# A change to a kernel

A Trainium2 kernel in raw Bass. Each change is traced through the code before it is run; then its result is given, and at the end why.

## The inputs

The reference program's inputs, by name, type and shape:

~~~text
x: float32 [64, 128, 256]
ctx_1024: float32 [64, 128, 256]
L0_xattn_igate_w: float32 [8, 768]
L0_xattn_igate_b: float32 [8]
L0_xattn_fgate_w: float32 [8, 768]
L0_xattn_fgate_b: float32 [8]
L0_xattn_ln_scale: float32 [256]
L0_ffn_w1: float32 [1024, 256]
L0_ffn_conv_w: float32 [1024, 1, 3]
L0_ffn_conv_b: float32 [1024]
L0_ffn_w2: float32 [256, 1024]
~~~

## The kernel

This version passes the check below. Parts that the changes do not touch are left out, as marked.

~~~python
from contextlib import ExitStack
import concourse.bass as bass
from concourse import mybir
ALU = mybir.AluOpType
ACT = mybir.ActivationFunctionType
AX = mybir.AxisListType
F32 = mybir.dt.float32
BF16 = mybir.dt.bfloat16
F16 = mybir.dt.float16
P = 128
HEADS = 8
SEQS = 4
MAGIC = 1.5 * 2.0 ** 23
MASKED = -1e30
LN_EPS = 1e-5
# ... lines 16 to 22 stand in the diff
    def inc(self, instruction):
        instruction.then_inc(self.sem, 1)
        self.n += 1
    def value(self):
        return self.base + self.n
    def enter(self, base):
        self.base, self.n = base, 0
# ... lines 30 to 32 left out
def build_program(nc, x, ctx_in, igate_w, igate_b, fgate_w, fgate_b, ln_scale, w1, conv_w, conv_b, w2, out):
    B, S, D = x.shape
    DH = D // HEADS
    HID = w1.shape[0]
    KC = D // P
    HC = HID // P
    GROUPS = B // SEQS
    ROWS = HEADS * SEQS
    GATES = 2 * HEADS
    TOK = SEQS * S
    PARTS = 3
    PH = PARTS * HEADS
    assert S == P and DH == 32 and TOK == 512 and HC == 8 and ROWS == 32
    with ExitStack() as stack:
        def sb(name, shape, dt):
            return stack.enter_context(nc.sbuf_tensor(name, shape, dt))
        def sem(name):
            return stack.enter_context(nc.semaphore(name))
        ident_f = sb("ident_f", [P, P], F32)
        ident_b = sb("ident_b", [P, P], BF16)
        ident_h = sb("ident_h", [P, P], F16)
# ... lines 54 to 61 stand in the diff
        w1t = sb("w1t", [P, KC, HID], F16)
        w2t = sb("w2t", [P, HC, D], F16)
        w_abs = sb("w_abs", [P, 2, HC], F32)
        w_abs1 = sb("w_abs1", [P, 2], F32)
        w_mean = sb("w_mean", [P, 2], F32)
        w_scale = sb("w_scale", [P, 2], F32)
        conv_raw = sb("conv_raw", [P, HC, 3], F32)
# ... lines 69 to 74 stand in the diff
        ve1 = sb("ve1", [P, SEQS], F32)
# ... lines 76 to 81 stand in the diff
        zmin = sb("zmin", [ROWS, S], F32)
        softp = sb("softp", [ROWS, S], F32)
        csum = sb("csum", [ROWS, S], F32)
# ... lines 85 to 91 left out
        exp_l = sb("exp_l", [2 * PH, SEQS, S], BF16)
        exp_r = sb("exp_r", [2 * PH, SEQS, HEADS, S], BF16)
        floor_t = sb("floor_t", [P, HEADS, SEQS], F32)
        decay = sb("decay", [P, 2, 2, 4 * S], F32)
        cmat = sb("cmat", [P, 2, 2, 4, S], F32)
        rowabs = sb("rowabs", [P, HEADS], F32)
        norm = sb("norm", [P, HEADS], F32)
        rnorm = sb("rnorm", [P, HEADS], F32)
        hcell = sb("hcell", [P, SEQS, D], F32)
        st2 = sb("st2", [P, SEQS, 6], F32)
# ... lines 102 to 108 stand in the diff
        mv3 = sb("mv3", [P, SEQS, 2], F32)
        ve3 = sb("ve3", [P, SEQS], F32)
        rs3 = sb("rs3", [P, SEQS], F32)
        xn3 = sb("xn3", [P, SEQS, D], F32)
# ... lines 113 to 117 left out
        xt = sb("xt", [P, 2 * KC, TOK], F16)
        hid = sb("hid", [P, HC, TOK], F32)
        absm = sb("absm", [P, 2, TOK], F32)
        mx4 = sb("mx4", [P, SEQS], F32)
        deq4 = sb("deq4", [P, SEQS], F32)
        q4 = sb("q4", [P, SEQS], F32)
        out4 = sb("out4", [P, SEQS], F32)
        q4_rows = sb("q4_rows", [P, TOK], F32)
# ... lines 126 to 133 stand in the diff
        consts = sem("consts")
        w_sum = sem("w_sum")
        w_tot = sem("w_tot")
        w_q = sem("w_q")
        w_tr = sem("w_tr")
# ... lines 139 to 144 stand in the diff
        qk_psum = sem("qk_psum")
        qk_ready = sem("qk_ready")
# ... lines 147 to 153 left out
        split_in = sem("split_in")
# ... lines 155 to 158 left out
        decayed = sem("decayed")
        scores = sem("scores")
        cmat_ready = sem("cmat_ready")
        cell_psum = sem("cell_psum")
        cell_ready = sem("cell_ready")
        stats2 = sem("stats2")
        rstd2 = sem("rstd2")
        mid_ready = sem("mid_ready")
        mid_kept = sem("mid_kept")
# ... lines 168 to 173 left out
        xt_psum = sem("xt_psum")
        xt_ready = sem("xt_ready")
        hid_psum = sem("hid_psum")
        mid_tap = sem("mid_tap")
        conv_done = sem("conv_done")
# ... lines 179 to 183 left out
        scale_rows = sem("scale_rows")
        scaled4 = sem("scaled4")
        rounded = sem("rounded")
# ... lines 187 to 189 left out
        dve_step = Count(sem("dve_step"))
        act_step = Count(sem("act_step"))
        pool_step = Count(sem("pool_step"))
# ... lines 193 to 196 left out
        def _(sp):
            def hold(s, value):
                wait_apart(sp, s, value, passed)
            sp.dma_start(gate_raw[0:HEADS, :], igate_w).then_inc(const_in, 16)
            sp.dma_start(gate_raw[HEADS:GATES, :], fgate_w).then_inc(const_in, 16)
            with nc.allow_non_contiguous_dma(reason="biases and taps, once"):
                for j, b in enumerate((igate_b, fgate_b)):
                    sp.dma_start(gate_bias[:, j:j + 1],
                                 bass.AP(b.tensor, 0, [[1, HEADS], [0, SEQS], [1, 1]])).then_inc(const_in, 16)
                sp.dma_start(conv_raw[:], conv_w.rearrange("(c p) a k -> p c (a k)", p=P)).then_inc(const_in, 16)
                sp.dma_start(conv_bias[:], conv_b.rearrange("(c p) -> p c", p=P)).then_inc(const_in, 16)
            sp.dma_start(ln_row[:], bass.AP(ln_scale.tensor, 0, [[0, P], [1, D]])).then_inc(const_in, 16)
            sp.dma_start(w_raw[:, 0, :].rearrange("p (c d) -> p c d", c=HC),
# ... lines 210 to 223 stand in the diff
                    hold(split_in, 16 * (1 + HEADS) * g)
                for kind in range(2):
                    sp.dma_start(parts_dram[kind].rearrange("a h b s -> (h b) a s"),
                                 split[kind * ROWS:(kind + 1) * ROWS]).then_inc(split_out, 16)
                hold(split_out, 32 * g + 32)
# ... lines 229 to 248 stand in the diff
            def setup():
                pe.wait_ge(consts, 1)
# ... lines 251 to 258 left out
                for w in range(2):
                    for c in range(HC * KC // 4):
# ... lines 261 to 263 left out
                        for q in range(4):
                            k = 4 * c + q
                            mm = pe.transpose(dst[:, q * P:(q + 1) * P], w_tern[:, w, k * P:(k + 1) * P], ident_h[:])
                        mm.then_inc(w_tr, 1)
# ... lines 268 to 285 stand in the diff
                    pe.wait_ge(decayed, 2 * SEQS * g)
                for c in range(2 * KC):
                    mm = pe.matmul(b_dec[:, i * GATES:(i + 1) * GATES], qk[:, i, c, :], gate_wt[:, c, :],
# ... lines 289 to 291 left out
            def turn_gates(g):
                pe.wait_ge(gates_ready, g + 1)
                for kind in range(2):
                    mm = pe.transpose(b_aux[0:ROWS, kind * S:(kind + 1) * S], gates[:, kind].rearrange("p h b -> p (h b)"),
                                      ident_f[:])
                mm.then_inc(gates_t, 1)
# ... lines 298 to 342 stand in the diff
                        k = a * KC + c
                        mm = pe.transpose(dst[:, k * S:(k + 1) * S], halves[:, i, a, c * P:(c + 1) * P], ident_h[:])
                mm.then_inc(xt_psum, 1)
# ... lines 346 to 367 stand in the diff
                    pe.wait_ge(rounded, HC * g + HC)
                    if nxt is not None:
                        pe.wait_ge(floor_done, nxt + 1)
                if i:
                    pe.wait_ge(result, SEQS * g + i)
                for c in range(HC):
# ... lines 374 to 438 stand in the diff
                act.wait_ge(act_step.sem, act_step.value())
                act.activation(softp[:], softp[:], ACT.Ln, bias=1.0).then_inc(softp_ready, 1)
            def floor_of(g):
                act.wait_ge(split_ready, g + 1)
                act.activation(floor_exp[:], floor_log[:], ACT.Exp).then_inc(floor_ready, 1)
            def keep(g, i):
                act.wait_ge(mid_ready, SEQS * g + i + 1)
                act.activation(x_mid[:, bass.ds(g * SEQS + i, 1), :].rearrange("p a d -> p (a d)"), mid[:, i, :],
                               ACT.Copy).then_inc(mid_kept, 1)
            def decays(g, i):
                for k in range(2):
# ... lines 450 to 456 stand in the diff
                act.wait_ge(deq_ready, SEQS * g + i + 1)
                act.activation(halves[:, i, 0, :], xn3[:, i, :], ACT.Copy).then_inc(high_ready, 1)
            def copy_xt(g, i):
                act.wait_ge(xt_psum, SEQS * g + i + 1)
                act.activation(xt[:, :, i * S:(i + 1) * S],
                               b_tr[:].bitcast(F16)[:, 0:2 * D].rearrange("p (c s) -> p c s", c=2 * KC),
# ... lines 463 to 526 stand in the diff
                for t in (ident_f, ident_b, ident_h):
                    pool.affine_select(out=t[:], in_=t[:], compare_op=ALU.not_equal, fill=1.0, base=0,
                                       pattern=[[-1, P]], channel_multiplier=1)
                pool.affine_select(out=mask[:], in_=mask[:], compare_op=ALU.is_ge, fill=MASKED, base=0,
# ... lines 531 to 539 stand in the diff
                return pool.tensor_tensor(rs[:, lo:lo + n], ve[:, lo:lo + n], half_neg[:, 0:n], ALU.pow)
            def rstd_x(g):
                wait_apart(pool, stats1, g + 1, passed)
                rstd(mv1, ve1, rs1, 0, SEQS).then_inc(rstd1, 1)
            def rstd_cell(g, p):
                wait_apart(pool, stats2, 2 * g + p + 1, passed)
                rstd(mv2, ve2, rs2, 2 * p, 2).then_inc(rstd2, 1)
            def norm_mid(g, p):
                wait_apart(pool, stats3, 2 * g + p + 1, passed)
                step(rstd(mv3, ve3, rs3, 2 * p, 2))
                for i in (2 * p, 2 * p + 1):
                    last = pool.tensor_scalar(xn3[:, i, :], mid[:, i, :], mv3[:, i, 0:1], rs3[:, i:i + 1], ALU.subtract, ALU.mult)
                last.then_inc(normed3, 1)
            def quantise_mid(g, p):
                wait_apart(pool, scale3, 2 * g + p + 1, passed)
                for i in (2 * p, 2 * p + 1):
                    step(pool.tensor_scalar(xn3[:, i, :], xn3[:, i, :], q3[:, i:i + 1], MAGIC, ALU.mult, ALU.add))
                    pool.tensor_scalar(xn3[:, i, :], xn3[:, i, :], -MAGIC, deq3[:, i:i + 1],
                                       ALU.add, ALU.mult).then_inc(deq_ready, 1)
            def scale_hidden(g, c):
# ... lines 560 to 593 stand in the diff
                dve_step.inc(ins)
                dve.wait_ge(dve_step.sem, dve_step.value())
# ... lines 596 to 633 left out
            def norm_x(g):
                dve.wait_ge(rstd1, g + 1)
                for i in range(SEQS):
                    dve.tensor_scalar(xn1[:, i, :], x_in[:, i, :], mv1[:, i, 0:1], rs1[:, i:i + 1],
                                      ALU.subtract, ALU.mult).then_inc(normed1, 1)
            def copy_gates(g):
                dve.wait_ge(gates_psum, g + 1)
                dve.tensor_copy(gates[:].rearrange("p k h b -> p (k h) b"),
                                b_dec[:, 0:SEQS * GATES].rearrange("p (b k) -> p k b", b=SEQS)).then_inc(gates_ready, 1)
# ... lines 643 to 664 left out
            def floor_rows(g):
                dve.wait_ge(floor_tp, g + 1)
                dve.tensor_scalar(floor_t[:].rearrange("p h b -> p (h b)"), b_aux[:, 0:ROWS], CELL_EPS, None,
                                  ALU.add).then_inc(floor_done, 1)
                dve.wait_ge(floor_done, g + 1)
            def weigh(g, i):
                for k in range(2):
                    dve.wait_ge(scores, 2 * SEQS * g + 2 * i + k + 1)
# ... lines 673 to 684 stand in the diff
                o = b_out[:].rearrange("p (h e) -> p h e", h=HEADS)
                step(dve.tensor_reduce(rowabs[:], o[:, :, DH:DH + 1], AX.X, ALU.max, apply_absolute_value=True))
# ... lines 687 to 695 left out
                if i % 2:
                    ins.then_inc(stats2, 1)
            def row(g, i):
                return x_mid[:, bass.ds(g * SEQS + i, 1), :].rearrange("p a d -> p (a d)")
# ... lines 700 to 711 stand in the diff
                dve_step.inc(ins)
                wait_apart(dve, dve_step.sem, dve_step.value(), passed)
                for i in (2 * p, 2 * p + 1):
                    ins = dve.bn_aggr(mv3[:, i, :], st3[:, i, :])
                ins.then_inc(stats3, 1)
            def max_mid(g, p):
# ... lines 718 to 721 left out
                step(dve.reciprocal(inv3[:, lo:hi], deq3[:, lo:hi]))
                dve.tensor_scalar(q3[:, lo:hi], inv3[:, lo:hi], XSCALE, None, ALU.mult).then_inc(scale3, 1)
# ... lines 724 to 735 stand in the diff
                dve.wait_ge(silu_done, HC * g + 4 * half + 4)
                ins = dve.tensor_reduce(absm[:, half, :], hid[:, 4 * half:4 * half + 4, :].rearrange("p c n -> p n c"),
                                        AX.X, ALU.max, apply_absolute_value=True)
                if half:
                    step(ins)
# ... lines 741 to 747 stand in the diff
            def round_hidden(g, c):
                dve.wait_ge(scaled4, HC * g + c + 1)
                dve.tensor_scalar(hq[:, c, :], hid[:, c, :], MAGIC, MAGIC, ALU.add, ALU.subtract).then_inc(rounded, 1)
            def finish(g, i):
                if i == 0:
                    dve.wait_ge(mid_kept, SEQS * (g + 1))
# ... lines 754 to 827 stand in the diff
    import concourse.bacc as bacc
    from concourse.bass_utils import run_bass_kernel_spmd
# ... lines 830 to 833 left out
    arrays, args = {}, []
    for name, a in given:
        a = np.ascontiguousarray(a)
        arrays[f"in_{name}"] = a
        args.append(nc.dram_tensor(f"in_{name}", a.shape, mybir.dt.from_np(a.dtype), kind="ExternalInput").ap())
# ... lines 839 to 842 left out
~~~

## The check

Each version is built for the chip and then run in the instruction-level simulator with its race detector on. The run must end, and the outputs must be finite and agree with the reference within bounds. A version can fail by a data race, a semaphore race, a deadlock, NaN or inf, wrong values, a read of memory that it has not written, or a refusal by the build. The simulator fills memory that was never written with NaN and refuses most reads of bytes that still belong to an earlier tile.

## Change 1, to the kernel above

~~~diff
--- before.py
+++ after.py
@@ -16,7 +16,6 @@
 CELL_EPS = 1e-6
 TINY = 1e-5
 XSCALE = 1024.0
-SLOT_HEAD = [0, 4, 1, 5, 2, 6, 3, 7]
 class Count:
     def __init__(self, sem):
         self.sem, self.base, self.n = sem, 0, 0
@@ -54,8 +53,6 @@
         ones_f = sb("ones_f", [P, P], F32)
         mask = sb("mask", [P, 4, P], BF16)
         half_neg = sb("half_neg", [P, SEQS], F32)
-        gate_raw = sb("gate_raw", [GATES, 3 * D], F32)
-        gate_qc = sb("gate_qc", [GATES, 2 * D], F32)
         gate_wt = sb("gate_wt", [P, 2 * KC, GATES], F32)
         gate_bias = sb("gate_bias", [ROWS, 2], F32)
         ln_row = sb("ln_row", [P, D], F32)
@@ -69,6 +66,8 @@
         tap = sb("tap", [P, HC, 3], F32)
         conv_bias = sb("conv_bias", [P, HC], F32)
         x_in = sb("x_in", [P, SEQS, D], F32)
+        ctx_rows = sb("ctx_rows", [P, SEQS, D], F32)
+        x_res = sb("x_res", [P, SEQS, D], F32)
         vals = sb("vals", [P, SEQS * D + DH], F32)
         st1 = sb("st1", [P, SEQS, 6], F32)
         mv1 = sb("mv1", [P, SEQS, 2], F32)
@@ -76,6 +75,7 @@
         rs1 = sb("rs1", [P, SEQS], F32)
         xn1 = sb("xn1", [P, SEQS, D], F32)
         qk = sb("qk", [P, SEQS, 2 * KC, S], F32)
+        q_heads = sb("q_heads", [P, SEQS, KC, 4, S], F32)
         gates = sb("gates", [P, 2, HEADS, SEQS], F32)
         zf = sb("zf", [ROWS, S], F32)
         zneg = sb("zneg", [ROWS, S], F32)
@@ -102,7 +102,6 @@
         mv2 = sb("mv2", [P, SEQS, 2], F32)
         ve2 = sb("ve2", [P, SEQS], F32)
         rs2 = sb("rs2", [P, SEQS], F32)
-        scaled = sb("scaled", [P, SEQS, D], F32)
         mid = sb("mid", [P, SEQS, D], F32)
         x_mid = sb("x_mid", [P, B, D], F32)
         st3 = sb("st3", [P, SEQS, 6], F32)
@@ -126,8 +125,11 @@
         hq = sb("hq", [P, HC, TOK], F16)
         w_raw = hid[:].rearrange("p (w c) n -> p w (c n)", w=2)
         w_tern = hq[:].rearrange("p (w c) n -> p w (c n)", w=2)
+        gate_raw = xn3[0:GATES].rearrange("p b d -> p (b d)")[:, 0:3 * D]
+        gate_qc = mid[0:GATES].rearrange("p b d -> p (b d)")[:, 0:2 * D]
         bank = [stack.enter_context(nc.psum_tensor(f"bank{i}", [P, 512], F32)) for i in range(4, 8)]
-        ring = stack.enter_context(nc.psum_tensor("ring", [P, 4, 512], F32))
+        b_hid = stack.enter_context(nc.psum_tensor("hidden", [P, 2, 512], F32))
+        b_score = stack.enter_context(nc.psum_tensor("score", [P, 2, 512], F32))
         b_dec, b_aux, b_out, b_tr = bank
         parts_dram = nc.dram_tensor("gate_parts", [2, PARTS, HEADS, SEQS, S], BF16, kind="Internal").ap()
         const_in = sem("const_in")
@@ -139,6 +141,7 @@
         w_ev = sem("w_ev")
         x_landed = sem("x_landed")
         ctx_landed = sem("ctx_landed")
+        kept = sem("kept")
         stats1 = sem("stats1")
         rstd1 = sem("rstd1")
         normed1 = sem("normed1")
@@ -210,14 +213,22 @@
                          w1.rearrange("(c p) d -> p c d", p=P)).then_inc(const_in, 16)
             sp.dma_start(w_raw[:, 1, :].rearrange("p (c d) -> p c d", c=KC),
                          w2.rearrange("(c p) d -> p c d", p=P)).then_inc(const_in, 16)
+            def keep(g):
+                if type(g) is not int or g > 0:
+                    hold(mid_ready, SEQS * g)
+                hold(x_landed, 16 * g + 16)
+                sp.dma_start(x_res[:], x_in[:]).then_inc(kept, 16)
+                if type(g) is not int or g > 0:
+                    hold(cell_psum, SEQS * g)
+                hold(ctx_landed, 16 * g + 16)
+                sp.dma_start(vals[:, 0:SEQS * D], ctx_rows[:].rearrange("p b d -> p (b d)")).then_inc(kept, 16)
             def load(g):
                 if type(g) is not int or g > 0:
-                    hold(mid_ready, SEQS * g)
+                    hold(kept, 32 * g)
+                    hold(normed1, SEQS * g)
+                    hold(qk_psum, SEQS * g)
                 sp.dma_start(x_in[:], x[bass.ds(g * SEQS, SEQS)].rearrange("b s d -> s b d")).then_inc(x_landed, 16)
-                if type(g) is not int or g > 0:
-                    hold(cell_psum, SEQS * g)
-                sp.dma_start(vals[:, 0:SEQS * D].rearrange("p (b d) -> p b d", b=SEQS),
-                             ctx_in[bass.ds(g * SEQS, SEQS)].rearrange("b s d -> s b d")).then_inc(ctx_landed, 16)
+                sp.dma_start(ctx_rows[:], ctx_in[bass.ds(g * SEQS, SEQS)].rearrange("b s d -> s b d")).then_inc(ctx_landed, 16)
             def relayout(g):
                 hold(split_ready, g + 1)
                 if type(g) is not int or g > 0:
@@ -229,20 +240,31 @@
                 if type(g) is not int or g > 0:
                     hold(exponent, 2 * SEQS * g)
                 sp.dma_start(exp_l[0:PH], parts_dram[0].rearrange("a h b s -> (a h) b s")).then_inc(split_in, 16)
-                for j, h in enumerate(SLOT_HEAD):
-                    sp.dma_start(exp_r[PH + h:2 * PH:HEADS, :, j, :], parts_dram[1][:, h]).then_inc(split_in, 16)
+                for h in range(HEADS):
+                    sp.dma_start(exp_r[PH + h:2 * PH:HEADS, :, h, :], parts_dram[1][:, h]).then_inc(split_in, 16)
             def store(g):
                 hold(result, SEQS * g + SEQS)
                 sp.dma_start(out[bass.ds(g * SEQS, SEQS)].rearrange("b s d -> s b d"),
                              x_mid[:, bass.ds(g * SEQS, SEQS), :]).then_inc(stored, 16)
+            def body(last, f, a2, a1):
+                if a2 is not None:
+                    keep(a2)
+                if a1 is not None:
+                    load(a1)
+                if last is not None:
+                    store(last)
+                if a1 is not None:
+                    relayout(a1)
             load(0)
             sp.wait_ge(consts, 1)
             relayout(0)
-            with sp.Fori(0, GROUPS - 1) as g:
-                load(g + 1)
-                relayout(g + 1)
-                store(g)
-            store(GROUPS - 1)
+            body(None, None, 0, 1)
+            body(None, 0, 1, 2)
+            with sp.Fori(1, GROUPS - 2) as g:
+                body(g - 1, g, g + 1, g + 2)
+            body(GROUPS - 3, GROUPS - 2, GROUPS - 1, None)
+            body(GROUPS - 2, GROUPS - 1, None, None)
+            body(GROUPS - 1, None, None, None)
             sp.wait_ge(stored, 16 * GROUPS)
         @block.tensor
         def _(pe):
@@ -268,18 +290,21 @@
                         n += 1
                 pe.wait_ge(w_ev, 9)
             def turn_qk(g, i):
-                if i:
-                    pe.wait_ge(qk_ready, SEQS * g + i)
-                elif type(g) is not int or g > 0:
-                    pe.wait_ge(xt_ready, SEQS * g)
+                free_b_tr(g, i)
                 pe.wait_ge(normed1, SEQS * g + i + 1)
                 for c in range(KC):
                     pe.transpose(b_tr[:, c * S:(c + 1) * S], xn1[:, i, c * P:(c + 1) * P], ident_f[:])
                 pe.wait_ge(ctx_landed, 16 * g + 16)
                 for c in range(KC):
-                    mm = pe.transpose(b_tr[:, (KC + c) * S:(KC + c + 1) * S],
-                                      vals[:, i * D + c * P:i * D + (c + 1) * P], ident_f[:])
+                    mm = pe.transpose(b_tr[:, (KC + c) * S:(KC + c + 1) * S], ctx_rows[:, i, c * P:(c + 1) * P],
+                                      ident_f[:])
                 mm.then_inc(qk_psum, 1)
+            def free_b_tr(g, i):
+                if type(g) is not int or g > (0 if i == 3 else 1):
+                    if i in (0, 3):
+                        pe.wait_ge(xt_ready, SEQS * (g - 1) + (2 if i else 0))
+                if i:
+                    pe.wait_ge(qk_ready, SEQS * g + i)
             def gate(g, i):
                 pe.wait_ge(qk_ready, SEQS * g + i + 1)
                 if i == 0 and (type(g) is not int or g > 0):
@@ -298,45 +323,43 @@
             def turn_floor(g):
                 wait_apart(pe, floor_ready, g + 1, passed)
                 pe.transpose(b_aux[:, 0:ROWS], floor_exp[:], ident_f[0:ROWS, 0:ROWS]).then_inc(floor_tp, 1)
-            def exponents(g, i):
+            def weights(g, i):
                 if i == 0:
                     pe.wait_ge(split_in, 16 * (1 + HEADS) * g + 16 * (1 + HEADS))
-                for k in range(2):
-                    pe.wait_ge(decayed, 2 * SEQS * g + 2 * i + k)
+                for c in range(KC):
+                    if type(g) is not int or g + i + c > 0:
+                        pe.wait_ge(decayed, 2 * SEQS * g + 2 * i + c)
                     pe.matmul(b_dec[:], ident_b[:], mask[:].rearrange("p j s -> p (j s)"), start=True, stop=False)
-                    pe.matmul(b_dec[:], exp_l[:, i, :],
-                              exp_r[:, i, 4 * k:4 * k + 4, :].rearrange("p j s -> p (j s)"),
+                    pe.matmul(b_dec[:], exp_l[:, i, :], exp_r[:, i, 4 * c:4 * c + 4, :].rearrange("p j s -> p (j s)"),
                               start=False, stop=True).then_inc(exponent, 1)
-                    if k == 0:
-                        score_half(g, i, 0)
-                score_half(g, i, 1)
-            def score_half(g, i, k):
-                if i:
-                    pe.wait_ge(cmat_ready, 2 * SEQS * g + 2 * i + k - 1)
-                else:
-                    pe.wait_ge(cmat_ready, 2 * SEQS * g)
-                for r in (2 * k, 2 * k + 1):
-                    for c in range(KC):
-                        mm = pe.matmul(ring[:, r, c * S:(c + 1) * S], qk[DH * r:DH * (r + 1), i, KC + c, :],
-                                       qk[DH * r:DH * (r + 1), i, c, :], start=True, stop=True)
-                mm.then_inc(scores, 1)
+                    if i:
+                        pe.wait_ge(cmat_ready, 2 * SEQS * g + 2 * i + c - 1)
+                    elif type(g) is not int or g > 0:
+                        pe.wait_ge(cmat_ready, 2 * SEQS * g)
+                    pe.matmul(b_score[:, c, :], qk[:, i, KC + c, :], q_heads[:, i, c].rearrange("p r s -> p (r s)"),
+                              start=True, stop=True).then_inc(scores, 1)
             def values(g, i):
-                pe.wait_ge(cell_ready, SEQS * g + i)
+                if i == 0:
+                    pe.wait_ge(kept, 32 * g + 32)
+                if type(g) is not int or g + i > 0:
+                    pe.wait_ge(cell_ready, SEQS * g + i)
                 v = vals[:]
-                for j, h in enumerate(SLOT_HEAD):
-                    if j % 4 == 0:
-                        pe.wait_ge(cmat_ready, 2 * SEQS * g + 2 * i + j // 4 + 1)
+                for h in range(HEADS):
+                    if h % 4 == 0:
+                        pe.wait_ge(cmat_ready, 2 * SEQS * g + 2 * i + h // 4 + 1)
                     at = i * D + h * DH
                     value_and_ones = bass.AP(v.tensor, v.offset + at, [list(v.ap[0]), [SEQS * D - at, 2], [1, DH]])
-                    mm = pe.matmul(b_out[:, 2 * DH * h:2 * DH * (h + 1)], cmat[:, i % 2, j // 4, j % 4, :],
+                    mm = pe.matmul(b_out[:, 2 * DH * h:2 * DH * (h + 1)], cmat[:, i % 2, h // 4, h % 4, :],
                                    value_and_ones, start=True, stop=True)
                 mm.then_inc(cell_psum, 1)
-            def turn_ffn_in(g, i):
+            def turn_ffn_in(g, i, nxt):
                 pe.wait_ge(low_ready, SEQS * g + i + 1)
-                if i:
+                if i in (1, 3):
                     pe.wait_ge(xt_ready, SEQS * g + i)
+                elif nxt is not None:
+                    pe.wait_ge(qk_ready, SEQS * nxt + (3 if i == 0 else 4))
                 else:
-                    pe.wait_ge(qk_ready, SEQS * g + SEQS)
+                    pe.wait_ge(xt_ready, SEQS * g + i)
                 dst = b_tr[:].bitcast(F16)
                 for a in range(2):
                     for c in range(KC):
@@ -346,22 +369,23 @@
             def hidden(g, c):
                 if c == 0:
                     pe.wait_ge(xt_ready, SEQS * g + SEQS)
-                    pe.wait_ge(cmat_ready, 2 * SEQS * g + 2 * SEQS)
-                if c >= 4:
-                    pe.wait_ge(conv_done, HC * g + c - 3)
+                    if type(g) is not int or g > 0:
+                        pe.wait_ge(scale_rows, g)
+                if c >= 2:
+                    pe.wait_ge(conv_done, HC * g + c - 1)
                 for k in range(2 * KC):
-                    mm = pe.matmul(ring[:, c % 4, :], w1t[:, k % KC, c * P:(c + 1) * P], xt[:, k, :],
+                    mm = pe.matmul(b_hid[:, c % 2, :], w1t[:, k % KC, c * P:(c + 1) * P], xt[:, k, :],
                                    start=k == 0, stop=k == 2 * KC - 1)
                 mm.then_inc(hid_psum, 1)
             def turn_max(g):
                 pe.wait_ge(absmax, g + 1)
                 for i in range(SEQS):
-                    mm = pe.transpose(ring[:, 0, i * P:(i + 1) * P], absm[:, 0, i * S:(i + 1) * S], ident_f[:])
+                    mm = pe.transpose(b_hid[:, 0, i * P:(i + 1) * P], absm[:, 0, i * S:(i + 1) * S], ident_f[:])
                 mm.then_inc(max_t, 1)
             def spread_scale(g):
                 pe.wait_ge(scale4, g + 1)
                 for i in range(SEQS):
-                    mm = pe.transpose(ring[:, 1, i * S:(i + 1) * S], q4[:, i:i + 1].broadcast_to([P, P]), ident_f[:])
+                    mm = pe.transpose(b_hid[:, 1, i * S:(i + 1) * S], q4[:, i:i + 1].broadcast_to([P, P]), ident_f[:])
                 mm.then_inc(scale_psum, 1)
             def ffn_out(g, i, nxt):
                 if i == 0:
@@ -374,65 +398,83 @@
                     mm = pe.matmul(b_aux[:, 0:D], hq[:, c, i * S:(i + 1) * S], w2t[:, c, :],
                                    start=c == 0, stop=c == HC - 1)
                 mm.then_inc(ffn_psum, 1)
-            def first_half(g, nxt):
-                for c in range(HC):
-                    hidden(g, c)
-                    if nxt is not None and c >= 2:
-                        if c % 2 == 0:
-                            turn_qk(nxt, (c - 2) // 2)
-                        else:
-                            gate(nxt, (c - 3) // 2)
-                if nxt is not None:
-                    turn_qk(nxt, 3)
-                    gate(nxt, 3)
-                    turn_gates(nxt)
-                turn_max(g)
-                spread_scale(g)
-                if nxt is not None:
-                    turn_floor(nxt)
-            def second_half(g, nxt):
-                if nxt is not None:
-                    pe.wait_ge(scale_rows, g + 1)
-                    exponents(nxt, 0)
-                    exponents(nxt, 1)
-                    values(nxt, 0)
-                    exponents(nxt, 2)
-                    values(nxt, 1)
-                    exponents(nxt, 3)
-                    values(nxt, 2)
-                    values(nxt, 3)
-                    ffn_out(g, 0, nxt)
-                    turn_ffn_in(nxt, 0)
-                    ffn_out(g, 1, nxt)
-                    turn_ffn_in(nxt, 1)
-                    ffn_out(g, 2, nxt)
-                    ffn_out(g, 3, nxt)
-                    turn_ffn_in(nxt, 2)
-                    turn_ffn_in(nxt, 3)
-                else:
-                    for i in range(SEQS):
-                        ffn_out(g, i, nxt)
+            def body(last, f, a2, a1):
+                def ffn(c):
+                    if f is not None:
+                        hidden(f, c)
+                def end(i):
+                    if last is not None:
+                        ffn_out(last, i, a2)
+                def pre(i):
+                    if a1 is not None:
+                        turn_qk(a1, i)
+                def gates_of(i):
+                    if a1 is not None:
+                        gate(a1, i)
+                def cell(w, v):
+                    if a2 is not None:
+                        if w is not None:
+                            weights(a2, w)
+                        if v is not None:
+                            values(a2, v)
+                def feed(i):
+                    if a2 is not None:
+                        turn_ffn_in(a2, i, a1)
+                ffn(0)
+                ffn(1)
+                cell(0, None)
+                ffn(2)
+                cell(1, 0)
+                ffn(3)
+                end(0)
+                cell(2, 1)
+                ffn(4)
+                end(1)
+                pre(0)
+                cell(3, 2)
+                ffn(5)
+                end(2)
+                gates_of(0)
+                pre(1)
+                cell(None, 3)
+                ffn(6)
+                end(3)
+                gates_of(1)
+                pre(2)
+                feed(0)
+                ffn(7)
+                gates_of(2)
+                feed(1)
+                pre(3)
+                gates_of(3)
+                if a1 is not None:
+                    turn_gates(a1)
+                feed(2)
+                if f is not None:
+                    turn_max(f)
+                    spread_scale(f)
+                feed(3)
+                if a1 is not None:
+                    turn_floor(a1)
             setup()
-            for i in range(SEQS):
-                turn_qk(0, i)
-                gate(0, i)
-            turn_gates(0)
-            turn_floor(0)
-            for i in range(SEQS):
-                exponents(0, i)
-                values(0, i)
-            for i in range(SEQS):
-                turn_ffn_in(0, i)
-            with pe.Fori(0, GROUPS - 1) as g:
-                first_half(g, g + 1)
-                second_half(g, g + 1)
-            first_half(GROUPS - 1, None)
-            second_half(GROUPS - 1, None)
+            body(None, None, None, 0)
+            body(None, None, 0, 1)
+            body(None, 0, 1, 2)
+            with pe.Fori(1, GROUPS - 2) as g:
+                body(g - 1, g, g + 1, g + 2)
+            body(GROUPS - 3, GROUPS - 2, GROUPS - 1, None)
+            body(GROUPS - 2, GROUPS - 1, None, None)
+            body(GROUPS - 1, None, None, None)
         @block.scalar
         def _(act):
             def copy_qk(g, i):
                 act.wait_ge(qk_psum, SEQS * g + i + 1)
-                act.activation(qk[:, i].rearrange("p c s -> p (c s)"), b_tr[:], ACT.Copy).then_inc(qk_ready, 1)
+                act.activation(qk[:, i].rearrange("p c s -> p (c s)"), b_tr[:], ACT.Copy)
+                for r in range(4):
+                    rows = slice(DH * r, DH * (r + 1))
+                    ins = act.activation(q_heads[rows, i, :, r, :], b_tr[rows, 0:KC * S].rearrange("p (c s) -> p c s", c=KC),
+                                         ACT.Copy)
+                ins.then_inc(qk_ready, 1)
             def log_sigmoid(g):
                 act.wait_ge(z_ready, g + 1)
                 act_step.inc(act.activation(softp[:], zneg[:], ACT.Exp))
@@ -450,7 +492,7 @@
                     act.wait_ge(exponent, 2 * SEQS * g + 2 * i + k + 1)
                     if i >= 2:
                         act.wait_ge(cmat_ready, 2 * SEQS * g + 2 * (i - 2) + k + 1)
-                    else:
+                    elif type(g) is not int or g > 0:
                         act.wait_ge(cmat_ready, 2 * SEQS * g)
                     act.activation(decay[:, i % 2, k, :], b_dec[:], ACT.Exp).then_inc(decayed, 1)
             def high(g, i):
@@ -463,64 +505,83 @@
                                ACT.Copy).then_inc(xt_ready, 1)
             def middle_tap(g, c):
                 act.wait_ge(hid_psum, HC * g + c + 1)
-                act.activation(hid[:, c, :], ring[:, c % 4, :], ACT.Identity, bias=conv_bias[:, c:c + 1],
+                if type(g) is not int or g > 0:
+                    act.wait_ge(rounded, HC * (g - 1) + c + 1)
+                act.activation(hid[:, c, :], b_hid[:, c % 2, :], ACT.Identity, bias=conv_bias[:, c:c + 1],
                                scale=tap[:, c, 1:2]).then_inc(mid_tap, 1)
             def silu(g, c):
                 act.wait_ge(conv_done, HC * g + c + 1)
                 act.activation(hid[:, c, :], hid[:, c, :], ACT.Silu).then_inc(silu_done, 1)
             def copy_scale(g):
                 act.wait_ge(scale_psum, g + 1)
-                act.activation(q4_rows[:], ring[:, 1, :], ACT.Copy).then_inc(scale_rows, 1)
-            def first_half(g, nxt):
-                for c in range(HC):
-                    middle_tap(g, c)
-                    if c:
-                        silu(g, c - 1)
-                    if nxt is not None and c >= 2 and c % 2 == 0:
-                        copy_qk(nxt, (c - 2) // 2)
-                silu(g, HC - 1)
-                if nxt is not None:
-                    copy_qk(nxt, 3)
+                act.activation(q4_rows[:], b_hid[:, 1, :], ACT.Copy).then_inc(scale_rows, 1)
+            def body(last, f, a2, a1):
+                def tap_of(*chunks):
+                    if f is not None:
+                        for c in chunks:
+                            middle_tap(f, c)
+                def silus(*chunks):
+                    if f is not None:
+                        for c in chunks:
+                            silu(f, c)
+                def when(group, do, i):
+                    if group is not None:
+                        do(group, i)
+                tap_of(0, 1)
+                when(a2, decays, 0)
+                tap_of(2)
+                when(a2, decays, 1)
+                tap_of(3)
+                when(a2, decays, 2)
+                tap_of(4)
+                when(a2, decays, 3)
+                when(a1, copy_qk, 0)
+                tap_of(5)
+                when(a2, keep, 0)
+                when(a2, keep, 1)
+                silus(0, 1)
+                when(a1, copy_qk, 1)
+                silus(2, 3)
+                tap_of(6)
+                when(a2, high, 0)
+                when(a2, high, 1)
+                when(a1, copy_qk, 2)
+                tap_of(7)
+                when(a2, copy_xt, 0)
+                when(a2, copy_xt, 1)
+                silus(4, 5)
+                when(a1, copy_qk, 3)
+                when(a2, keep, 2)
+                when(a2, keep, 3)
+                silus(6, 7)
+                when(a2, high, 2)
+                when(a2, high, 3)
+                if a1 is not None:
                     act.preload_act_table_set("natural_log_exp_and_others")
-                    log_sigmoid(nxt)
-                copy_scale(g)
-                if nxt is not None:
-                    floor_of(nxt)
-            def second_half(g, nxt):
-                for i in range(SEQS):
-                    decays(nxt, i)
-                for i in range(2):
-                    keep(nxt, i)
-                for i in range(2):
-                    high(nxt, i)
-                for i in range(2):
-                    copy_xt(nxt, i)
-                for i in range(2, SEQS):
-                    keep(nxt, i)
-                for i in range(2, SEQS):
-                    high(nxt, i)
-                for i in range(2, SEQS):
-                    copy_xt(nxt, i)
+                    log_sigmoid(a1)
+                when(a2, copy_xt, 2)
+                if f is not None:
+                    copy_scale(f)
+                when(a2, copy_xt, 3)
+                if a1 is not None:
+                    floor_of(a1)
             act.preload_act_table_set("natural_log_exp_and_others")
-            for i in range(SEQS):
-                copy_qk(0, i)
-            log_sigmoid(0)
-            floor_of(0)
-            second_half(None, 0)
-            with act.Fori(0, GROUPS - 1) as g:
-                act_step.enter(g + 1)
-                first_half(g, g + 1)
-                second_half(g, g + 1)
+            body(None, None, None, 0)
+            body(None, None, 0, 1)
+            body(None, 0, 1, 2)
+            with act.Fori(1, GROUPS - 2) as g:
+                act_step.enter(g + 2)
+                body(g - 1, g, g + 1, g + 2)
                 assert act_step.n == 1
-            act_step.enter(GROUPS)
-            first_half(GROUPS - 1, None)
+            body(GROUPS - 3, GROUPS - 2, GROUPS - 1, None)
+            body(GROUPS - 2, GROUPS - 1, None, None)
         @block.gpsimd
         def _(pool):
             def step(ins):
                 pool_step.inc(ins)
                 wait_apart(pool, pool_step.sem, pool_step.value(), passed)
             def setup():
-                for t, v in ((ident_f, 0.0), (ident_b, 0.0), (ident_h, 0.0), (mask, 0.0), (exp_r, 0.0),
+                for t, v in ((ident_f, 0.0), (ident_b, 0.0), (ident_h, 0.0), (mask, 0.0), (exp_r, 0.0), (q_heads, 0.0),
                              (exp_l, 1.0), (ones_f, 1.0), (half_neg, -0.5)):
                     last = pool.memset(t[:], v)
                 step(pool.memset(vals[:, SEQS * D:], 1.0))
@@ -531,9 +592,9 @@
                                    pattern=[[0, 4], [1, P]], channel_multiplier=-1)
                 for i in range(SEQS):
                     for a in range(PARTS):
-                        v = exp_r[:, i].rearrange("p (r c) s -> p r c s", c=2)
+                        v = exp_r[:, i]
                         step(pool.affine_select(out=v, in_=v, compare_op=ALU.not_equal, fill=1.0, base=-HEADS * a,
-                                                pattern=[[-1, 4], [-4, 2], [0, S]], channel_multiplier=1))
+                                                pattern=[[-1, HEADS], [0, S]], channel_multiplier=1))
                 pool.nop().then_inc(consts, 1)
             def rstd(mv, ve, rs, lo, n):
                 step(pool.tensor_scalar(ve[:, lo:lo + n], mv[:, lo:lo + n, 1], LN_EPS, 1.0, ALU.add, ALU.mult))
@@ -560,34 +621,36 @@
                 if c == 0:
                     pool.wait_ge(scale_rows, g + 1)
                 pool.tensor_tensor(hid[:, c, :], hid[:, c, :], q4_rows[:], ALU.mult).then_inc(scaled4, 1)
-            def second_half(g, nxt):
-                tail = (lambda c: scale_hidden(g, c)) if g is not None else (lambda c: None)
-                for c in range(5):
-                    tail(c)
-                if nxt is not None:
-                    rstd_cell(nxt, 0)
-                tail(5)
-                tail(6)
-                if nxt is not None:
-                    norm_mid(nxt, 0)
-                tail(7)
-                if nxt is not None:
-                    quantise_mid(nxt, 0)
-                    rstd_cell(nxt, 1)
-                    norm_mid(nxt, 1)
-                    quantise_mid(nxt, 1)
+            def body(last, f, a2, a1):
+                def products(*chunks):
+                    if last is not None:
+                        for c in chunks:
+                            scale_hidden(last, c)
+                products(0, 1, 2, 3)
+                if a1 is not None:
+                    rstd_x(a1)
+                products(4, 5, 6, 7)
+                if a2 is not None:
+                    rstd_cell(a2, 0)
+                    norm_mid(a2, 0)
+                    quantise_mid(a2, 0)
+                    rstd_cell(a2, 1)
+                    norm_mid(a2, 1)
+                    quantise_mid(a2, 1)
             setup()
-            rstd_x(0)
-            second_half(None, 0)
+            body(None, None, None, 0)
+            body(None, None, 0, 1)
+            body(None, 0, 1, 2)
             per_group = 11
             start = pool_step.value()
-            with pool.Fori(0, GROUPS - 1) as g:
-                pool_step.enter(g * per_group + start)
-                rstd_x(g + 1)
-                second_half(g, g + 1)
+            with pool.Fori(1, GROUPS - 2) as g:
+                pool_step.enter((g - 1) * per_group + start)
+                body(g - 1, g, g + 1, g + 2)
                 assert pool_step.n == per_group, pool_step.n
-            pool_step.enter(start + (GROUPS - 1) * per_group)
-            second_half(GROUPS - 1, None)
+            pool_step.enter(start + (GROUPS - 3) * per_group)
+            body(GROUPS - 3, GROUPS - 2, GROUPS - 1, None)
+            body(GROUPS - 2, GROUPS - 1, None, None)
+            body(GROUPS - 1, None, None, None)
         @block.vector
         def _(dve):
             def step(ins):
@@ -673,12 +736,11 @@
                     dve.wait_ge(decayed, 2 * SEQS * g + 2 * i + k + 1)
                     if i >= 2:
                         dve.wait_ge(cell_psum, SEQS * g + i - 1)
-                    else:
+                    elif type(g) is not int or g > 0:
                         dve.wait_ge(cell_psum, SEQS * g)
                     dve.scalar_tensor_tensor(
-                        out=cmat[:, i % 2, k].rearrange("p (r c) s -> p r (c s)", r=2),
-                        in0=ring[:, 2 * k:2 * k + 2, 0:2 * S], scalar=DH ** -0.5,
-                        in1=decay[:, i % 2, k, :].rearrange("p (r c) -> p r c", r=2),
+                        out=cmat[:, i % 2, k].rearrange("p r s -> p (r s)"), in0=b_score[:, k, :],
+                        scalar=DH ** -0.5, in1=decay[:, i % 2, k, :],
                         op0=ALU.mult, op1=ALU.mult).then_inc(cmat_ready, 1)
             def cell_norm(g, i):
                 dve.wait_ge(cell_psum, SEQS * g + i + 1)
@@ -700,12 +762,14 @@
             def residual(g, p):
                 dve.wait_ge(rstd2, 2 * g + p + 1)
                 for i in (2 * p, 2 * p + 1):
-                    step(dve.scalar_tensor_tensor(out=scaled[:, i, :], in0=hcell[:, i, :], scalar=mv2[:, i, 0:1],
+                    step(dve.scalar_tensor_tensor(out=hcell[:, i, :], in0=hcell[:, i, :], scalar=mv2[:, i, 0:1],
                                                   in1=ln_row[:], op0=ALU.subtract, op1=ALU.mult))
                     if i == 0:
-                        dve.wait_ge(mid_kept, SEQS * g)
-                    dve.scalar_tensor_tensor(out=mid[:, i, :], in0=scaled[:, i, :], scalar=rs2[:, i:i + 1],
-                                             in1=x_in[:, i, :], op0=ALU.mult, op1=ALU.add).then_inc(mid_ready, 1)
+                        dve.wait_ge(kept, 32 * g + 32)
+                        if type(g) is not int or g > 0:
+                            dve.wait_ge(mid_kept, SEQS * g)
+                    dve.scalar_tensor_tensor(out=mid[:, i, :], in0=hcell[:, i, :], scalar=rs2[:, i:i + 1],
+                                             in1=x_res[:, i, :], op0=ALU.mult, op1=ALU.add).then_inc(mid_ready, 1)
                 dve.wait_ge(mid_ready, SEQS * g + 2 * p + 2)
                 for i in (2 * p, 2 * p + 1):
                     ins = dve.bn_stats(st3[:, i, :], mid[:, i, :])
@@ -724,12 +788,16 @@
             def low(g, i):
                 dve.wait_ge(high_ready, SEQS * g + i + 1)
                 dve.tensor_tensor(halves[:, i, 1, :], xn3[:, i, :], halves[:, i, 0, :], ALU.subtract).then_inc(low_ready, 1)
-            def outer_taps(g, c):
-                h = ring[:, c % 4, :].rearrange("p (b s) -> p b s", b=SEQS)
+            def left_tap(g, c):
+                h = b_hid[:, c % 2, :].rearrange("p (b s) -> p b s", b=SEQS)
                 t = hid[:, c, :].rearrange("p (b s) -> p b s", b=SEQS)
                 dve.wait_ge(mid_tap, HC * g + c + 1)
-                step(dve.scalar_tensor_tensor(out=t[:, :, 1:], in0=h[:, :, :S - 1], scalar=tap[:, c, 0:1],
-                                              in1=t[:, :, 1:], op0=ALU.mult, op1=ALU.add))
+                dve_step.inc(dve.scalar_tensor_tensor(out=t[:, :, 1:], in0=h[:, :, :S - 1], scalar=tap[:, c, 0:1],
+                                                      in1=t[:, :, 1:], op0=ALU.mult, op1=ALU.add))
+            def right_tap(g, c):
+                h = b_hid[:, c % 2, :].rearrange("p (b s) -> p b s", b=SEQS)
+                t = hid[:, c, :].rearrange("p (b s) -> p b s", b=SEQS)
+                dve.wait_ge(dve_step.sem, dve_step.value())
                 dve.scalar_tensor_tensor(out=t[:, :, :S - 1], in0=h[:, :, 1:], scalar=tap[:, c, 2:3],
                                          in1=t[:, :, :S - 1], op0=ALU.mult, op1=ALU.add).then_inc(conv_done, 1)
             def chunk_max(g, half):
@@ -741,7 +809,7 @@
                     dve.tensor_tensor(absm[:, 0, :], absm[:, 0, :], absm[:, 1, :], ALU.max).then_inc(absmax, 1)
             def token_scale(g):
                 dve.wait_ge(max_t, g + 1)
-                step(dve.tensor_reduce(mx4[:], ring[:, 0, :].rearrange("p (b j) -> p b j", b=SEQS), AX.X, ALU.max))
+                step(dve.tensor_reduce(mx4[:], b_hid[:, 0, :].rearrange("p (b j) -> p b j", b=SEQS), AX.X, ALU.max))
                 step(dve.tensor_scalar(deq4[:], mx4[:], TINY, 1.0 / 127.0, ALU.max, ALU.mult))
                 dve.reciprocal(q4[:], deq4[:]).then_inc(scale4, 1)
                 dve_step.inc(dve.tensor_scalar(out4[:], deq4[:], w_mean[:, 1:2], None, ALU.mult))
@@ -754,74 +822,72 @@
                 dve.wait_ge(ffn_psum, SEQS * g + i + 1)
                 dve.scalar_tensor_tensor(out=row(g, i), in0=b_aux[:, 0:D], scalar=out4[:, i:i + 1], in1=row(g, i),
                                          op0=ALU.mult, op1=ALU.add).then_inc(result, 1)
-            def first_half(g, nxt):
-                for c in range(HC):
-                    outer_taps(g, c)
-                    if nxt is not None and c == 0:
-                        stats_x(nxt)
-                    if nxt is not None and c == 1:
-                        norm_x(nxt)
-                    if c == 5:
-                        chunk_max(g, 0)
-                if nxt is not None:
-                    copy_gates(nxt)
-                    gate_z(nxt)
-                chunk_max(g, 1)
-                if nxt is not None:
-                    gate_scans(nxt)
-                token_scale(g)
-                if nxt is not None:
-                    floor_rows(nxt)
-            def second_half(g, nxt):
-                rounds = (lambda *cs: [round_hidden(g, c) for c in cs]) if g is not None else (lambda *cs: None)
-                ends = (lambda i: finish(g, i)) if g is not None else (lambda i: None)
-                weigh(nxt, 0)
-                rounds(0, 1)
-                weigh(nxt, 1)
-                cell_norm(nxt, 0)
-                rounds(2, 3)
-                weigh(nxt, 2)
-                cell_norm(nxt, 1)
-                rounds(4)
-                weigh(nxt, 3)
-                residual(nxt, 0)
-                cell_norm(nxt, 2)
-                rounds(5, 6)
-                cell_norm(nxt, 3)
-                max_mid(nxt, 0)
-                rounds(7)
-                residual(nxt, 1)
-                ends(0)
-                low(nxt, 0)
-                low(nxt, 1)
-                ends(1)
-                max_mid(nxt, 1)
-                ends(2)
-                ends(3)
-                low(nxt, 2)
-                low(nxt, 3)
+            def body(last, f, a2, a1):
+                def conv(*chunks):
+                    if f is not None:
+                        for c in chunks:
+                            left_tap(f, c)
+                        for c in chunks:
+                            right_tap(f, c)
+                def when(group, do, *args):
+                    if group is not None:
+                        do(group, *args)
+                for c in range(4):
+                    when(last, round_hidden, c)
+                conv(0, 1)
+                when(a1, stats_x)
+                when(a2, weigh, 0)
+                for c in range(4, 6):
+                    when(last, round_hidden, c)
+                conv(2)
+                when(a1, norm_x)
+                when(a2, weigh, 1)
+                for c in range(6, HC):
+                    when(last, round_hidden, c)
+                when(a2, cell_norm, 0)
+                conv(3)
+                when(a2, weigh, 2)
+                when(a2, cell_norm, 1)
+                when(last, finish, 0)
+                conv(4)
+                when(a2, residual, 0)
+                when(a2, weigh, 3)
+                when(a2, cell_norm, 2)
+                when(last, finish, 1)
+                conv(5)
+                when(a2, max_mid, 0)
+                when(last, finish, 2)
+                when(a2, cell_norm, 3)
+                when(f, chunk_max, 0)
+                when(a2, residual, 1)
+                conv(6)
+                when(last, finish, 3)
+                when(a2, low, 0)
+                when(a2, low, 1)
+                conv(7)
+                when(a2, max_mid, 1)
+                when(a1, copy_gates)
+                when(a1, gate_z)
+                when(a2, low, 2)
+                when(f, chunk_max, 1)
+                when(a1, gate_scans)
+                when(a2, low, 3)
+                when(f, token_scale)
+                when(a1, floor_rows)
             setup()
-            stats_x(0)
-            norm_x(0)
-            copy_gates(0)
-            gate_z(0)
-            gate_scans(0)
-            floor_rows(0)
-            second_half(None, 0)
+            body(None, None, None, 0)
+            body(None, None, 0, 1)
+            body(None, 0, 1, 2)
             per_group = 50
             start = dve_step.value()
-            with dve.Fori(0, GROUPS - 1) as g:
-                dve_step.enter(g * per_group + start)
-                first_half(g, g + 1)
-                second_half(g, g + 1)
+            with dve.Fori(1, GROUPS - 2) as g:
+                dve_step.enter((g - 1) * per_group + start)
+                body(g - 1, g, g + 1, g + 2)
                 assert dve_step.n == per_group, dve_step.n
-            dve_step.enter(start + (GROUPS - 1) * per_group)
-            last = GROUPS - 1
-            first_half(last, None)
-            for c in range(HC):
-                round_hidden(last, c)
-            for i in range(SEQS):
-                finish(last, i)
+            dve_step.enter(start + (GROUPS - 3) * per_group)
+            body(GROUPS - 3, GROUPS - 2, GROUPS - 1, None)
+            body(GROUPS - 2, GROUPS - 1, None, None)
+            body(GROUPS - 1, None, None, None)
 def kernel(x, ctx_1024, L0_xattn_igate_w, L0_xattn_igate_b, L0_xattn_fgate_w, L0_xattn_fgate_b,
            L0_xattn_ln_scale, L0_ffn_w1, L0_ffn_conv_w, L0_ffn_conv_b, L0_ffn_w2):
     import numpy as np
~~~

### Trace

1. Hunks in order:
   - `SLOT_HEAD` goes.
   - `gate_raw` and `gate_qc` become views of `xn3` and `mid`.
   - `ctx_rows`, `x_res` and `q_heads` are added, and `scaled` goes.
   - `ring` splits into `b_hid` and `b_score`, two banks each.
   - Semaphore `kept` is added.
   - SP gains `keep`, new `load` holds and `body`.
   - PE gets `free_b_tr`, `weights`, new `values` and `turn_ffn_in` waits, and two-bank `hidden`.
   - ACT: `copy_qk` fills `q_heads`, and `middle_tap` waits on `rounded`.
   - Pool: `q_heads` memset and a new `exp_r` pattern.
   - DVE: `weigh` reads `b_score`, `residual` works in place in `hcell`, and the taps split in two.
   - Every engine runs three pipeline stages.

2. Layout. D=256, KC=2. Channel c*128+32r belongs to head 4c+r. `q_heads[rows, i, :, r, :]` fills only rows 32r..32r+31 of slot r; the rest is the memset zero. The full K=128 product therefore gives head 4c+r in slot r. `exp_r` now uses slot h, and the select puts ones where p = 8a+h, matching `(a h)` in `exp_l`. `values` reads `cmat[:, i % 2, h // 4, h % 4, :]`. All agree. One fp32 output is 512 columns, one bank; PSUM is 4+2+2 = 8 banks.

3. Space. Growth is 4+4+16 KiB, less 3+2+4: 15 KiB net. `x_mid` takes B KiB. Some buffers are not printed, so the total cannot be formed.

4. Aliases. `gate_raw` lies in `xn3`, first overwritten by `norm_mid(0,0)`; `gate_qc` in `mid`, first overwritten by `residual(0,0)`. Both follow `stats2` or `rstd2`, which need gates of group 0, which use the finished `gate_wt`. The setup reads precede these.

5. Input buffers. In `body(g-1, g, g+1, g+2)`, `keep(g+1)` holds `mid_ready` 4(g+1) and `cell_psum` 4(g+1), so group g has finished with `x_res` and `vals`. Can `load(g+2)` overwrite `x_in` or `ctx_rows` early? It holds `kept` 32(g+2), `normed1` 4(g+2) and `qk_psum` 4(g+2): all readers of group g+1. Two DMAs share `kept`, but every wait asks for the full 32 per group, and the next pair comes only after that. For g=0, `keep(0)` needs no reader and `load(1)` waits for 32. `values` and `residual` wait `kept` 32g+32.

6. `b_tr`. The order is qk0, qk1, qk2, feed0, feed1, qk3, feed2, feed3. qk0 of a1 waits `xt_ready` 4(a1-1), the previous feed3. feed0 waits `qk_ready` 4·a1+3; feed1 waits `xt_ready` 4·a2+1; qk3 waits 4·a2+2; feed2 waits `qk_ready` 4·a1+4; feed3 waits `xt_ready` 4·a2+3. With a1 absent, feeds wait 4g+i. Every reader is covered.

7. `qk` and `q_heads` have one copy. `copy_qk(a1,0)` needs qk0, issued after weights 2 of a2; qk1 to qk3 follow weights 3. Matmuls complete in program order, as the Trainium skill's TensorE page states, so weights i has read slot i before its overwrite. ACT is strict FIFO and the last of the five copies carries `qk_ready`; four-row-group starts at 0/32/64/96 stay on the same partitions.

8. `b_score` bank c: weights i waits `cmat_ready` 8g+2i+c-1, precisely the count after `weigh(i-1)` half c. `b_dec`: weights waits `decayed` 8g+2i+c, and gate 0 of a1 waits 8·a1, all decays of a2. The next weights wait for `split_in`, which follows the gate copy. No open overlap.

9. `b_hid`. Chunk 2 waits `conv_done` 8f+1 before using bank 0; chunk 7 waits 8f+6, covering chunk 5. `turn_max` follows `absmax`, after all taps. Next chunk 0 waits `scale_rows`, which follows `scale4` and thus the read of bank 0, and is itself the read of bank 1. In `conv(0, 1)`, both right taps wait for a step value covering both left taps.

10. `hid`, `hq`, `xt`. `middle_tap(f,c)` waits `rounded` 8(f-1)+c+1, so the previous contents are consumed. Could `copy_xt(a2,0)` overwrite `xt` before `hidden(f,7)`? ACT runs `tap_of(7)` first, which waits `hid_psum` 8f+8. `hq[c]` is rewritten after `finish` of the earlier group on DVE, which waited on the output matmuls.

11. `hcell` in place: the `step` wait separates the two operations, and `mid_ready` 4g+2p+2 is waited before later work. `mid` waits `mid_kept` 4g; Pool's read precedes `normed3`, consumed by the earlier `max_mid` (its wait is in left-out lines).

12. Deadlock, steady trip. Rounds 0-3 need Pool products 0-3. DVE runs taps 0 and 1, then `stats_x(a1)`; SP has no same-trip hold before load. Pool gets `stats1`, then finishes products 4-7. Rounds 6 and 7 come before `finish(last,0)`, so output 0 can run. `weigh(3)` needs PE past output 1, which needs `result` for 0, done earlier on DVE. ACT decays 3 follows tap 4, whose matmul waits `conv_done` 8f+3, done. `cell_norm(3)` needs qk1, whose `qk_ready` comes from copy 0 before tap 5. `conv(7)` needs feed0: low 0 is earlier, and copy 2 precedes tap 7. feed1 needs `copy_xt(0)` after tap 7. ACT `log_sigmoid` needs `gate_z`, reached after the gates. `absmax`, `max_t`, `scale4` and `copy_scale` follow with no backward edge.

13. First and last trips. `body(None, None, None, 0)` runs only the gate stage; the next two fill the pipe. At the end, `ffn_out(GROUPS-1, i, None)` needs only `rounded` and `result`; ACT correctly has no final body. SP stores each group once.

14. Counters. The loop makes GROUPS-3 trips. Pool: 1+2+4+4 = 11. ACT has taken 3 steps before g=1, and `enter(g + 2)` is 3. The DVE constant 50 holds: eight left-tap steps replace eight, and the in-place `hcell` operation replaces one. `start + (GROUPS - 3) * per_group` matches.

15. Forecast: a pass. The riskiest new access is the overwrite of `x_in` and `ctx_rows` one stage ahead, closed by `hold(kept, 32 * g)` with `hold(qk_psum, SEQS * g)`. What remains is the SBUF total and the unseen lines.

Verdict before the run: it passes the check (chance of passing: 80 in 100).

### Result

The version passed the check.

## Why change 1 passed

A near version failed with a data race:

~~~text
RaceCondition: Single-core race (core 0)
WRITE(xt) without proper synchronization with prior op READ(xt) which is PE instruction #288, but this WRITE is only synchronized with PE instructions through #287.
Prior Instruction I-681 :  PE Matmult wait:S[conv_done]>=6 out=[dt.float32@hidden_set+512:[[1024, 128], [1, 512]]] in=[dt.float16@xt_set:[[2048, 128], [1, 512]], dt.float16@w1t_set+896:[[2048, 128], [1, 128]]] start_tensor_calc=True stop_tensor_calc=False tile_size=(128, 128) tile_position=(0, 0) 
[cut]
~~~

From that version to this one:

~~~diff
--- before.py
+++ after.py
@@ -547,6 +547,6 @@
                 when(a2, high, 1)
                 when(a1, copy_qk, 2)
+                tap_of(7)
                 when(a2, copy_xt, 0)
-                tap_of(7)
                 when(a2, copy_xt, 1)
                 silus(4, 5)
~~~

The easiest place to break was `xt`. The pipeline now has the tensor queue turn the next group's input before the current group's last hidden chunk: `feed(0)` stands ahead of `ffn(7)`. `copy_xt` waits only for `xt_psum`, which `feed(0)` raises, so that wait says nothing about the `hidden` matmuls issued later. The line that keeps it right is `tap_of(7)` ahead of `when(a2, copy_xt, 0)`. `middle_tap` waits for `hid_psum` at 8f+8, which the last matmul of chunk 7 raises, and ScalarE is strict FIFO by the Trainium skill's page on TensorE, so no `copy_xt` write starts before every read of `xt`.

The near version swaps those two lines. Its message names an unordered WRITE(xt) against PE instruction #288, with the write synchronised only through #287. The printed matmul waits `conv_done`>=6, reads `w1t` from +896 (7 × 128) and writes bank 1 of `hidden`: chunk 7 of group 0. The write is likely `copy_xt(1, 0)`. In the earlier kernel the order of the halves protected this: all taps ran in `first_half`, all `copy_xt` in `second_half`. The rule comes from the code and the message.

On a chip. No chip run of this version is shown, and a pass in the simulator leaves that open.

The trace in hindsight. The forecast was right. Step 10 decided it: it asked about `copy_xt(a2,0)` against `hidden(f,7)` and closed it with `tap_of(7)` and `hid_psum` 8f+8, the very order that the near version breaks.
Step 12 is false in "SP has no same-trip hold before load": `load(g+2)` holds `kept` at 32(g+2), which the two DMAs of `keep(g+1)` in the same body raise. Their own holds concern groups already handled, so no cycle follows.
Step 1 is false in "Every engine runs three pipeline stages": `body(last, f, a2, a1)` spans four groups, and the tensor and vector queues work on all four, while the other three engines use three of them. Nothing in the forecast rests on it.
Step 3 left the SBUF total open and step 11 leaned on a left-out wait in `max_mid`; step 14 took the base of the DVE count 50 from the passing code. The pass settles the space, the count and the absence of deadlock in the simulator.

To carry over. When software pipelining puts the next group's producer ahead of the current group's last reader of a single-copy buffer, check that the engine which overwrites it first has a wait that covers that last reader, such as one on a semaphore which that reader raises. A wait on the producer's own semaphore does not cover reads issued after it.
